# A change to a kernel

A Trainium2 kernel in raw Bass. Each change is traced through the code before it is run; then its result is given, and at the end why.

## The inputs

From the reference program:

~~~python
kernel_name = 'mk_gnn_preln_d2_gnn_r64_707eb5'
~~~

The reference program's inputs, by name, type and shape:

~~~text
x: float32 [100000, 32]
src: int32 [50000]
dst: int32 [50000]
edge_attr_2: float32 [50000, 2]
L0_gnn_weight: float32 [9, 32, 32]
L0_gnn_root_w: float32 [32, 32]
L0_gnn_root_b: float32 [32]
L1_gnn_W_gat: float32 [32, 256]
L1_gnn_att_src: float32 [8, 32]
L1_gnn_att_dst: float32 [8, 32]
L1_gnn_bias_gat: float32 [32]
L1_gnn_w1: float32 [32, 128]
L1_gnn_b1: float32 [128]
L1_gnn_w2: float32 [128, 32]
L1_gnn_b2: float32 [32]
L1_gnn_g1: float32 [32]
L1_gnn_be1: float32 [32]
L1_gnn_g2: float32 [32]
L1_gnn_be2: float32 [32]
~~~

## The kernel

This version passes the check below. Parts that the changes do not touch are left out, as marked.

~~~python
import concourse.bass as bass
from concourse import mybir
from concourse.alu_op_type import AluOpType as ALU
from contextlib import ExitStack
F32 = mybir.dt.float32
I32 = mybir.dt.int32
ACT = mybir.ActivationFunctionType
AX = mybir.AxisListType
N, E, F, H, HID, KS = 100000, 50000, 32, 8, 128, 9
P = 125
TN = N // P
NB, NJ, CE = 5, 5, 16
SE = NJ * CE
TE = NB * SE
NC = NB * NJ
CN = TN // NC
W = CE * F
G = CE // 4
GF = 4 * F
WT = G * P
# ... lines 21 to 27 stand in the diff
CREDIT = 4
class Uses:
    def __init__(self, depth=1):
        self.depth, self.base, self.n = depth, 0, 0
    def next(self):
        self.at = self.base + self.n
        self.room = self.at + CREDIT - min(self.n, self.depth - 1)
# ... lines 35 to 37 left out
    def loop(self, b, per):
        self.first = self.base + self.n
        self.base, self.n = self.first + b * per, 0
    def end(self, times, per):
        assert self.n == per, (self.n, per)
        self.base, self.n = self.first + times * per, 0
# ... lines 44 to 48 left out
def waves(name, before):
    out = []
    for w in range(NJ if name else 2):
        wave = {}
        for part, lag in (("n3", 2), ("n2", 1), ("n1", 0), ("e2", 1), ("e1", 0)):
# ... lines 54 to 57 left out
        out.append(wave)
# ... lines 59 to 63 left out
def gnn_program(nc, x, src, dst, edge_attr, w0, root_w, root_b, w_gat, att_src, att_dst, bias_gat,
# ... lines 65 to 73 left out
    edge_slots = lambda a: a.rearrange("(b p s) -> p b s", b=NB, p=P)
    with ExitStack() as ctx:
        sb = lambda name, shape, dt=F32: ctx.enter_context(nc.sbuf_tensor(name, shape, dt))
        ps = lambda name: ctx.enter_context(nc.psum_tensor(name, [128, 512], F32))
        sem = lambda name: ctx.enter_context(nc.semaphore(name))
# ... lines 79 to 86 left out
        basis = region2[:, 0:TE * KS]
        products = region2[:, TE * KS:TE * KS + 2 * KS * GF]
        w0_bd = region2[:, 5904:5904 + KS * GF]
        attr = region1[:, 0:800]
        hats = region1[:, 800:3200]
        row_f = region1[0:33, 3200:3200 + 2 * NB * P]
        row_s = region1[0:1, 4500:4500 + 2 * NB * P]
        whole = region1[0:33, 5800:5800 + NB * P]
        row_i = region1[0:1, 6500:6500 + 2 * NB * P].bitcast(I32)
        dst_i = region1[:, 7800:7800 + TE].bitcast(I32)
        dst_f = region1[:, 8200:8200 + TE]
# ... lines 98 to 100 left out
        ring = sb("ring", [128, NJ, W])
# ... lines 102 to 104 left out
        xT = sb("xT", [128, 3, WT]); hT = sb("hT", [128, 5, WT])
        sq = sb("sq", [128, 4, W]); hrow = sb("hrow", [128, 4, W])
        var = sb("var", [128, 4, CE]); std = sb("std", [128, 4, CE]); rstd = sb("rstd", [128, 4, CE])
        hid = sb("hid", [128, 4, WT])
        stage = sb("stage", [128, W])
        ident = sb("ident", [128, 128]); ident_bias = sb("ident_bias", [128, 128]); center = sb("center", [128, GF])
        root_bd = sb("root_bd", [128, GF])
        gat_bd = sb("gat_bd", [128, H * GF])
        base_bd = sb("base_bd", [128, GF])
        att_vec = sb("att_vec", [128, 2 * H])
        att_bd = sb("att_bd", [128, 4, 2 * H]); src_bd = sb("src_bd", [128, 4, H])
        w1_q = sb("w1_q", [128, 4, HID]); w2_c = sb("w2_c", [128, F])
        cols = sb("cols", [128, 8])
        ones = sb("ones", [128, 128])
        bias_row = sb("bias_row", [128, 2, W])
        g2_b = sb("g2_b", [128, F]); be2_b = sb("be2_b", [128, F])
        cont = sb("cont", [128, TE]); cont_next = sb("cont_next", [128, TE])
        head = sb("head", [128, TE]); tail = sb("tail", [128, TE])
        degree = sb("degree", [128, TE])
        scatter_to = sb("scatter_to", [128, TE], I32)
        row_cont = sb("row_cont", [33, NB * P]); row_pass = sb("row_pass", [33, NB * P])
        row_pass_back = sb("row_pass_back", [33, NB * P])
        tails = sb("tails", [128, NB * (F + 1)]); tails_row = sb("tails_row", [33, 1 + P])
        carry_in = sb("carry_in", [33, P]); carry_row = sb("carry_row", [128, P]); carry_last = sb("carry_last", [33, 1])
        carry = sb("carry", [128, NB * (F + 1)])
        next_i = sb("next_i", [128, NB], I32)
        rows = hid[:, :, :].rearrange("p t w -> p (t w)")
        a_tails, a_in, a_carry = rows[0:F + 1, 0:1 + NB * P], rows[0:F + 1, 640:640 + NB * P], rows[0:F + 1, 1280:1280 + NB * P]
        flat = nodes[:, :, :].rearrange("p j w -> p (j w)")
        s_tails, s_in, s_carry = flat[0:H, 0:1 + NB * P], flat[0:H, 640:640 + NB * P], flat[0:H, 1280:1280 + NB * P]
        T = [ps(f"T{i}") for i in range(2)]
# ... lines 136 to 141 stand in the diff
        index_in = [sem(f"index_in{j}") for j in range(NJ)]
        ring_used = sem("ring_used")
        ring_saved = [sem(f"ring_saved{j}") for j in range(NJ)]
        ring_filled = sem("ring_filled")
        nodes_in = [sem(f"nodes_in{j}") for j in range(NJ)]
        nodes_ready = sem("nodes_ready")
        base_ready = sem("base_ready")
        rows_used = sem("rows_used")
        nodes_out = [sem(f"nodes_out{j}") for j in range(NJ)]
        spare_zero = sem("spare_zero")
        t_ready = sem("t_ready"); t_done = sem("t_done")
        c_ready = sem("c_ready"); c_done = sem("c_done")
        v_ready = sem("v_ready"); v_done = sem("v_done")
        f_ready = sem("f_ready"); f_done = sem("f_done")
        sq_ready = sem("sq_ready"); var_ready = sem("var_ready"); std_ready = sem("std_ready")
        dve_step = sem("dve_step")
        tails_ready = sem("tails_ready"); carry_ready = sem("carry_ready")
        exp_ready = sem("exp_ready")
        cleared = sem("cleared")
        exp_in = sem("exp_in")
        softmax_done = sem("softmax_done")
        sum_ready = sem("sum_ready")
        row_ready = sem("row_ready")
        stage_ready = sem("stage_ready"); msgs_done = sem("msgs_done")
        block = ctx.enter_context(nc.Block())
        unit = lambda t, k: t[0:P, k, :]
        BOOT = 0
# ... lines 169 to 177 stand in the diff
                rows = of.rearrange("(b p j s) -> b p j s", b=NB, p=P, j=NJ)
# ... lines 179 to 190 stand in the diff
                load(root_bd[q, q], root_w)
                load(gat[q, :], w_gat)
                load(w1_q[q, t, :], w1)
                load(cols[q, 1:2], g1.rearrange("(f a) -> f a", a=1))
                load(cols[q, 2:3], be1.rearrange("(f a) -> f a", a=1))
            load(cols[:, 0:1], b1.rearrange("(f a) -> f a", a=1))
            load(w2_c[:, :], w2)
            for k, v in enumerate((att_src, att_dst)):
                load(att[:, k, :], v.rearrange("(a h) f -> a (h f)", a=1).to_broadcast([128, H * F]))
            for k, v in enumerate((g2, be2)):
                load((g2_b, be2_b)[k][0:P, :], v.rearrange("(a f) -> a f", a=1).to_broadcast([P, F]))
            for k, v in enumerate((bias_gat, b2)):
# ... lines 203 to 214 stand in the diff
                if more:
                    index_load(src, b + 1, j, (b + 1) * DMAS)
                sp.dma_start(spare_rows[bass.ds(c, 1), :, :].rearrange("a p w -> (a p) w"), stage[0:P, :]).then_inc(spare_zero, 16)
                sp.wait_ge(nodes_ready, c + 1)
                for to in (x1_rows, x1_plain):
                    sp.dma_start(to[:, bass.ds(c * 2 * W, 2 * W)], nodes[0:P, j, :]).then_inc(nodes_out[j], 16)
# ... lines 221 to 226 stand in the diff
            for j in range(NJ):
                a_chunk(NB - 1, j, False)
            for j in range(NJ):
                sp.wait_ge(nodes_out[j], NB * 32)
            def node_load(u, i):
                sp.dma_start(nodes[0:P, i, 0:W], x1_plain[:, bass.ds(u * W, W)]).then_inc(nodes_in[i], 16)
            def node_store(u, i, ready):
                sp.wait_ge(nodes_ready, ready)
                sp.dma_start(out_rows[:, bass.ds(u * W, W)], nodes[0:P, i, 0:W]).then_inc(nodes_out[i], 16)
# ... lines 236 to 243 left out
            def unit_turn(name, b, i):
# ... lines 245 to 247 left out
                if following and i < UNITS[following]:
                    sp.wait_ge(nodes_out[i], stored[name][i] + (b + 1) * 16)
                    node_load(FIRST[name] + (b + 1) * n + i if following == name else FIRST[following] + i, i)
            def base_save(c, j):
                sp.wait_ge(base_ready, c + 1)
                sp.dma_start(base_dst[bass.ds(c, 1), :, :].rearrange("a p w -> (a p) w"), nodes[0:P, j, W:2 * W]).then_inc(ring_saved[j], 16)
            def wave_moves(name, b, w, wave):
                if name == "B":
                    more = not isinstance(b, int) or b < NB - 1
                    index_load(dst if more else src, b + 1 if more else 0, w, (2 * NB + b + 1) * DMAS)
                    sp.dma_start(x1_dst[bass.ds(b * NJ + w, 1), :, :].rearrange("a p w -> (a p) w"), ring[0:P, w, :]).then_inc(ring_saved[w], 16)
# ... lines 259 to 284 left out
            def e_load(c, j):
                sp.dma_start(nodes[0:P, j, 0:W], x1_dst[bass.ds(c, 1), :, :].rearrange("a p w -> (a p) w")).then_inc(nodes_in[j], 16)
                sp.dma_start(nodes[0:P, j, W:2 * W], base_dst[bass.ds(c, 1), :, :].rearrange("a p w -> (a p) w")).then_inc(nodes_in[j], 16)
            for j in range(NJ):
                sp.wait_ge(nodes_out[j], OUT_DONE[j])
                sp.wait_ge(ring_saved[j], NB * 32)
            sp.wait_ge(softmax_done, 1)
            for j in range(NJ):
                e_load(j, j)
            with sp.Fori(0, NB - 1) as b:
                for j in range(NJ):
                    sp.wait_ge(rows_used, b * NJ + j + 1)
                    e_load((b + 1) * NJ + j, j)
            for j in range(NJ):
                sp.wait_ge(ring_dma[j], 5 * NB * DMAS)
        @block.gpsimd
        def _(pool):
            pool.memset(ident[:, :], 0.0).then_inc(boot_pe, 1)
            pool.memset(w0_bd[:, :], 0.0).then_inc(boot_pool, 1)
            pool.memset(root_bd[:, :], 0.0).then_inc(boot_pool, 1)
            pool.memset(w1_q[:, :, :], 0.0).then_inc(boot_pool, 1)
            pool.wait_ge(boot_pe, 1)
# ... lines 307 to 311 left out
            pool.iota(scatter_to[:, :], pattern=[[P * SE, NB], [1, SE]], base=N, channel_multiplier=SE).then_inc(boot_pool, 1)
            def gather(table, rows, j):
                pool.sem_inc(cleared, 1)
                for s in range(CE):
                    pool.indirect_dma_start(
                        out=ring[0:P, j, s * F:(s + 1) * F], out_offset=None, in_=table[:, :],
                        in_offset=bass.IndirectOffsetOnAxis(ap=index[0:P, j, s:s + 1], axis=0)).then_inc(ring_dma[j], 16)
# ... lines 319 to 328 left out
            with pool.Fori(0, NB) as b:
                for j in range(NJ):
                    pool.wait_ge(ring_filled, b * NJ + j + 1)
                    pool.sem_inc(cleared, 1)
                    for s in range(CE):
                        pool.indirect_dma_start(
                            out=x1_table[:, :], out_offset=bass.IndirectOffsetOnAxis(ap=index_out[0:P, j, s:s + 1], axis=0),
                            in_=ring[0:P, j, s * F:(s + 1) * F], in_offset=None, compute_op=ALU.add).then_inc(ring_dma[j], 16)
            for j in range(NJ):
                pool.wait_ge(ring_dma[j], 2 * NB * DMAS)
# ... lines 339 to 357 left out
            with pool.Fori(0, NB) as b:
                for j in range(NJ):
                    pool.wait_ge(ring_filled, NC + b * NJ + j + 1)
                    pool.sem_inc(cleared, 1)
                    for s in range(CE):
                        pool.indirect_dma_start(
                            out=out[:, :], out_offset=bass.IndirectOffsetOnAxis(ap=index_out[0:P, j, s:s + 1], axis=0),
                            in_=ring[0:P, j, s * F:(s + 1) * F], in_offset=None,
                            bounds_check=last_row, oob_is_err=False).then_inc(ring_dma[j], 16)
        @block.tensor
        def _(pe):
# ... lines 369 to 371 left out
            def transpose(rows, then=None):
                at, bank = tq.next()
                pe.wait_ge(t_done, tq.room)
                for g in range(G):
                    i = nc.tensor.transpose(T[bank][:, g * P:(g + 1) * P], rows[:, g * GF:(g + 1) * GF], ident[0:P, 0:P])
                    i.then_inc(t_ready, 1) if g == G - 1 else None
                return at
            def product(cols_T, right, n=GF, bias=None, t_at=None, frees=None):
                at, bank = cq.next()
                pe.wait_ge(c_done, cq.room)
                if t_at is not None:
                    pe.wait_ge(t_done, t_at + 1 + CREDIT)
                if bias is not None:
                    mm(C[bank][0:P, :], ones[:, 0:P], bias_row[:, bias, :], start=True, stop=True, skip_group_check=True)
                for g in range(G):
                    i = mm(C[bank][0:P, g * n:(g + 1) * n], cols_T[:, g * P:(g + 1) * P], right,
                           start=bias is None, stop=True, skip_group_check=True)
                    if g == 0 and frees is not None:
                        i.then_inc(frees, 1)
# ... lines 391 to 403 stand in the diff
                for t in quarters:
                    at, bank = fq.next()
                    pe.wait_ge(f_done, fq.room)
                    mm(V[4 - fq.depth + bank][:, 0:WT], w1_q[:, t, :], nT, start=True, stop=True).then_inc(f_ready, 1)
            def back(nT):
                at, bank = cq.next()
                pe.wait_ge(c_done, cq.room)
                mm(C[bank][0:P, :], ones[:, 0:P], bias_row[:, 1, :], start=True, stop=True, skip_group_check=True)
                for g in range(G):
                    mm(C[bank][0:P, g * GF:(g + 1) * GF], nT[:, g * P:(g + 1) * P], center[:, :], start=False, stop=True, skip_group_check=True)
# ... lines 414 to 419 left out
            def to_T(cols_T, right, t_at, bias=None, plus=None):
# ... lines 421 to 423 left out
                if plus is not None:
                    mm(T[bank][0:P, :], ident_bias[0:P + 1, 0:P], plus, start=True, stop=True, skip_group_check=True)
                else:
                    mm(T[bank][0:P, :], ones[:, 0:P], bias_row[:, bias, :], start=True, stop=True, skip_group_check=True)
                for g in range(G):
                    i = mm(T[bank][0:P, g * GF:(g + 1) * GF], cols_T[:, g * P:(g + 1) * P], right, start=False, stop=True, skip_group_check=True)
                i.then_inc(t_ready, 1)
            def values(j, g, pieces):
                for q in pieces:
                    at, bank = vq.next()
                    pe.wait_ge(v_done, vq.room)
                    mm(V[bank][0:P, 0:3 * GF], hT[:, HE[j], g * P:(g + 1) * P], w0_bd[:, q * 3 * GF:(q + 1) * 3 * GF],
                       start=True, stop=True).then_inc(v_ready, 1)
            st_t, st = {}, {}
            def a_wave(jx, jh, jv, b):
# ... lines 439 to 443 left out
                def center_rows(k):
                    if jx is not None:
                        if k == 0:
                            pe.wait_ge(ring_dma[jx], (b + 1) * DMAS)
# ... lines 448 to 496 left out
            def joins(m, n, tail_cols, carries_in):
                for half in (0, 1):
                    pe.wait_ge((tails_ready, carry_ready)[half], m + 1)
                    for bb in range(NB):
                        at, bank = tq.next()
                        pe.wait_ge(t_done, tq.room)
                        if half == 0:
                            nc.tensor.transpose(T[bank][0:n, 0:P], tail_cols[0:P, bb * n:(bb + 1) * n], ident[0:P, 0:P]).then_inc(t_ready, 1)
                        else:
                            nc.tensor.transpose(T[bank][0:P, 0:n], carries_in[:, bb * P:(bb + 1) * P], ident[0:n, 0:n]).then_inc(t_ready, 1)
            tq.restart()
            joins(0, F + 1, tails, a_carry)
            def wave_products(wave, loaded, gathered):
                t = {}
                if "n3" in wave:
                    pe.wait_ge(c_done, st["n2"] + 1 + CREDIT)
                    t["n3"] = transpose(unit(hrow, 2))
                if "n2" in wave:
                    pe.wait_ge(c_done, st["n1"] + 1 + CREDIT)
                    t["n2"] = transpose(unit(hrow, 1))
                if "n3" in wave:
                    pe.wait_ge(t_done, t["n3"] + 1 + CREDIT)
                    hidden(xT[:, 2, :])
                if "n2" in wave:
                    st["n2"] = product(hT[:, 1, :], base_bd[:, :], bias=0, t_at=t["n2"])
                if "n1" in wave:
                    pe.wait_ge(nodes_in[wave["n1"][1]], loaded(wave["n1"]))
                    t["n1"] = transpose(nodes[0:P, wave["n1"][1], 0:W])
                if "e2" in wave:
                    pe.wait_ge(c_done, st["e1"] + 1 + CREDIT)
# ... lines 527 to 532 stand in the diff
                    to_T(hT[:, 0, :], base_bd[:, :], bias=0, t_at=t["e2"])
                    product(hT[:, 0, :], att_bd[:, :, :].rearrange("f t h -> f (t h)"), n=8 * H)
# ... lines 535 to 542 stand in the diff
            def wave_block(name, before, b):
                for wave in waves(name, before):
                    wave_products(wave, lambda unit_of: loads[unit_of[1]] + (b + 1) * 16,
                                  ({"B": 2, "D": 3}.get(name, 0) * NB + b + 1) * DMAS)
            before = None
            for name in "CBD":
                per = PER[name]
# ... lines 550 to 583 left out
            def e_block(x_block, y_block):
# ... lines 585 to 607 left out
                if x:
# ... lines 609 to 611 left out
                    nc.tensor.transpose(T[bank][:, 0:P], tails[0:P, 0:128], ident[0:P, 0:P]).then_inc(t_ready, 1)
                if y:
                    back(xT[:, 2, :])
                if x:
# ... lines 616 to 618 left out
                    nc.tensor.transpose(T[bank][0:P, 0:128], carry_row[:, :], ident[:, :]).then_inc(t_ready, 1)
# ... lines 620 to 627 left out
        def _(act):
# ... lines 629 to 631 left out
            act.wait_ge(boot_dve, 4)
            def evac(to, rows=128, width=WT, func=ACT.Copy, **kw):
                at, bank = tq.next()
                act.wait_ge(t_ready, at + 1)
                nc.scalar.activation(to, T[bank][0:rows, 0:width], func, **kw).then_inc(t_done, 1)
            def square(k, rows=None):
# ... lines 638 to 641 left out
                nc.scalar.activation(unit(sq, k), rows, ACT.Square).then_inc(sq_ready, 1)
            def root(k):
                at, _ = nq.next()
                act.wait_ge(var_ready, at + 1)
                nc.scalar.activation(unit(std, k), unit(var, k), ACT.Sqrt, scale=1.0 / F, bias=cols[0:P, 3:4]).then_inc(std_ready, 1)
            def hidden(quarters=range(4)):
                for t in quarters:
                    at, bank = fq.next()
                    act.wait_ge(f_ready, at + 1)
                    nc.scalar.activation(hid[:, t, :], V[4 - fq.depth + bank][:, 0:WT], ACT.Relu, bias=cols[:, 0:1]).then_inc(f_done, 1)
            def affine():
                evac(xT[:, 2, :], func=ACT.Identity, scale=cols[:, 1:2], bias=cols[:, 2:3])
            def a_wave(jx, jh):
                x, h = jx is not None, jh is not None
                if h: evac(hT[:, HE[jh], :]); evac(hT[:, 1, :]); root(2)
                if x: evac(xT[:, 0, :]); square(0)
                if h: evac(nodes[0:P, jh, 0:W], rows=P, width=W); evac(hT[:, 2, :])
                if x: root(0); evac(xT[:, 1, :]); square(1)
                if h:
                    evac(nodes[0:P, jh, W:2 * W], rows=P, width=W)
                    act.wait_ge(t_done, tq.at + 1 + CREDIT)
                    act.sem_inc(nodes_ready, 1)
                if x: root(1); evac(xT[:, 2, :]); square(2)
            def a_block(first, last=False):
                for w in range(2 if last else NJ):
                    a_wave(None if last else w, None if first and w == 0 or last and w == 1 else (w - 1) % NJ)
# ... lines 668 to 671 left out
                a_block(False)
                tq.end(NB - 1, 8 * NJ); cq.end(NB - 1, 3 * NJ); nq.end(NB - 1, 3 * NJ)
            a_block(False, True)
            def joins(n, to_rows):
                for bb in range(NB):
                    evac(to_rows[:, 1 + bb * P:1 + (bb + 1) * P], rows=n, width=P)
                for bb in range(NB):
# ... lines 679 to 688 stand in the diff
                    if "n1" in wave: evac(xT[:, 1, :])
# ... lines 690 to 695 stand in the diff
                            evac(nodes[0:P, wave["e2"][1], W:2 * W], rows=P, width=W)
# ... lines 697 to 704 stand in the diff
                per = PER[name]
                tq.restart(); cq.restart(); fq.restart()
                wave_block(name, before)
                with act.Fori(0, NB - 1) as b:
                    tq.loop(b, per["t"]); cq.loop(b, per["c"]); fq.loop(b, per["f"]); nq.loop(b, per["n"])
                    wave_block(name, name)
                    tq.end(NB - 1, per["t"]); cq.end(NB - 1, per["c"]); fq.end(NB - 1, per["f"]); nq.end(NB - 1, per["n"])
# ... lines 712 to 723 left out
            def e_block(x_block, y_block):
                x, y = x_block is not None, y_block is not None
                if x:
                    x_stage(x_block * NJ)
                    evac(hT[:, DIFF_T[0], :])
                for j in range(NJ):
# ... lines 730 to 732 left out
                    if y:
                        act.wait_ge(sum_ready, y_block * NJ + j + 1)
                        square(2, unit(hrow, 1))
                    if y2: hidden((0, 1))
                    if y2 and j > 1: root(3)
                    if y: root(2)
                    if y2: hidden((2, 3))
                    if more: evac(hT[:, DIFF_T[j + 1], :])
                    if y2: square(3)
                if y: affine(); hidden(); root(3)
                if x: evac(tails_row[0:F, 1:1 + P], rows=F, width=P)
                if y: square(3)
                if x: evac(carry[0:P, 0:F], rows=P, width=F)
                if y: root(3)
# ... lines 747 to 754 left out
        def _(dve):
            v = nc.vector
            steps = Uses()
            R = NB * P
            tq, cq, vq, nq, rq = Uses(2), Uses(2), Uses(4), Uses(), Uses(2)
            slots = lambda a: a.rearrange("p (s f) -> p s f", f=F)
            wide = lambda a: a.unsqueeze(2).to_broadcast([P, CE, F])
            def step(i):
                at, _ = steps.next()
                i.then_inc(dve_step, 1)
                dve.wait_ge(dve_step, at + 1)
# ... lines 766 to 786 stand in the diff
                step(v.tensor_tensor(tmp, gat[:, :], att[:, k, :], ALU.mult))
                step(v.tensor_reduce(att_vec[:, k * H:(k + 1) * H], heads(tmp), AX.X, ALU.add))
            for t in range(4):
                q = slice(t * F, (t + 1) * F)
                v.tensor_copy(att_bd[q, t, :], att_vec[q, :])
                v.tensor_copy(src_bd[q, t, :], att_vec[q, 0:H])
            mean = hrow[:, 1, 0:H]
            step(v.tensor_reduce(mean, heads(gat[:, :]), AX.X, ALU.add))
            step(v.tensor_scalar(mean, mean, 1.0 / F, None, ALU.mult))
            step(v.tensor_tensor(heads(tmp), heads(gat[:, :]), mean.unsqueeze(2).to_broadcast([128, H, F]), ALU.subtract))
            for t in range(4):
                q = slice(t * F, (t + 1) * F)
                i = v.tensor_scalar(gat_bd[q, :].rearrange("p (h t o) -> p h t o", h=H, t=4)[:, :, t, :], heads(hrow[q, 0, 0:H * F]),
                                    1.0 / H, None, ALU.mult)
            step(i)
            step(v.tensor_reduce(base_bd[:, :], gat_bd[:, :].rearrange("p (h c) -> p c h", h=H), AX.X, ALU.add))
            v.tensor_tensor(base_bd[:, :], base_bd[:, :], center[:, :], ALU.add)
            m1 = hrow[:, 2, 0:1]
            step(v.tensor_reduce(m1, w2_c[:, :], AX.X, ALU.add))
            step(v.tensor_scalar(m1, m1, 1.0 / F, None, ALU.mult))
            v.tensor_tensor(w2_c[:, :], w2_c[:, :], m1.to_broadcast([128, F]), ALU.subtract)
            for k in range(2):
                m2 = hrow[0:1, 2, 1 + k:2 + k]
                step(v.tensor_reduce(m2, bias_row[0:1, k, 0:F], AX.X, ALU.add))
                step(v.tensor_scalar(m2, m2, 1.0 / F, None, ALU.mult))
                step(v.tensor_tensor(bias_row[0:1, k, 0:F], bias_row[0:1, k, 0:F], m2.to_broadcast([1, F]), ALU.subtract))
# ... lines 813 to 860 stand in the diff
                dve.wait_ge(sq_ready, at + 1)
                v.tensor_reduce(unit(var, k), slots(unit(sq, k)), AX.X, ALU.add).then_inc(var_ready, 1)
                return at
            def scale_of(k, at):
                dve.wait_ge(std_ready, at + 1)
                step(v.reciprocal(unit(rstd, k), unit(std, k)))
# ... lines 867 to 870 left out
            def relu_rows(k, at):
                _, rows = bank_ready()
                scale_of(k, at)
                v.scalar_tensor_tensor(out=slots(unit(hrow, k)), in0=slots(rows), scalar=0.0, in1=wide(unit(rstd, k)),
                                       op0=ALU.max, op1=ALU.mult).then_inc(c_done, 1)
            def rows_over_std(k, at):
                at_c, rows = bank_ready()
                scale_of(k, at)
                v.tensor_tensor(slots(unit(hrow, k)), slots(rows), wide(unit(rstd, k)), ALU.mult).then_inc(c_done, 1)
                return at_c
            def scan_block(rows, b):
                here = bass.ds(b * SE, SE)
                feature = rows[0:P, :].rearrange("p (t f) -> p t f", f=F)
                dve.wait_ge(msgs_done, rq.at + 1 + CREDIT)
                for f in range(F):
                    i = v.tensor_tensor_scan(feature[:, here, f], cont[0:P, here], feature[:, here, f], 0.0, ALU.mult, ALU.add)
                step(i)
                return feature
            def join_rows(tails_in, joined_in, out_rows_, n, op, forward=True):
# ... lines 890 to 892 left out
                if forward:
                    step(v.tensor_tensor(joined_in, tails_in[:, 0:R], row_cont[0:n, :], ALU.mult))
                    v.tensor_tensor_scan(out_rows_, row_pass[0:n, :], joined_in, 0.0, ALU.mult, op).then_inc(carry_ready, 1)
                else:
                    v.memset(joined_in[:, R - 1:R], 0.0)
                    step(v.tensor_tensor(joined_in[:, 0:R - 1], tails_in[:, 2:R + 1], row_cont[0:n, 1:R], ALU.mult))
                    v.tensor_tensor_scan(out_rows_[:, ::-1], row_pass_back[0:n, ::-1], joined_in[:, ::-1], 0.0, ALU.mult, op).then_inc(carry_ready, 1)
# ... lines 900 to 902 left out
            def a_wave(x, cv):
                pending = []
                def products_of(g):
                    rq.next()
                    dve.wait_ge(msgs_done, rq.room)
                    for q in range(3):
                        at, bank = vq.next()
                        dve.wait_ge(v_ready, at + 1)
                        to = (g % 2) * KS * GF + q * 3 * GF
                        v.tensor_tensor(products[0:P, to:to + 3 * GF].rearrange("p (k o) -> p k o", o=F),
                                        V[bank][0:P, 0:3 * GF].rearrange("p (k o) -> p k o", o=F),
                                        basis[0:P, bass.ds((cv * G + g) * 4 * KS + q * 12, 12)].unsqueeze(2).to_broadcast([P, 12, F]),
                                        ALU.mult).then_inc(v_done, 1)
                    pending.append((g, at))
                def sum_of():
                    g, at = pending.pop(0)
                    dve.wait_ge(v_done, at + 1 + CREDIT)
                    v.tensor_reduce(msgs[0:P, bass.ds(cv * W + g * GF, GF)],
                                    products[0:P, (g % 2) * KS * GF:(g % 2 + 1) * KS * GF].rearrange("p (k c) -> p c k", k=KS),
                                    AX.X, ALU.add).then_inc(msgs_done, 1)
# ... lines 923 to 934 left out
            def a_block(b, first, last=False):
                for w in range(2 if last else NJ):
                    a_wave(not last, None if first and w < 2 else b * NJ + w - 2)
                    if w == 1 and not first:
# ... lines 939 to 949 left out
            v.tensor_copy(tails[0:P, :].rearrange("p (b f) -> p b f", f=F + 1)[:, :, 0:F],
                          msgs[0:P, :].rearrange("p (b s f) -> p b s f", b=NB, f=F)[:, :, SE - 1, :])
            step(v.tensor_tensor_scan(degree[0:P, :], cont[0:P, :], ones[0:P, 0:1].to_broadcast([P, TE]), 0.0, ALU.mult, ALU.add))
            v.memset(a_tails[:, 0:1], 0.0)
            v.tensor_copy(tails[0:P, :].rearrange("p (b f) -> p b f", f=F + 1)[:, :, F], by_block(degree)[:, :, SE - 1]).then_inc(tails_ready, 1)
            tq.base += 8 * NC
            join_rows(a_tails, a_in, a_carry, F + 1, ALU.add)
            masked_degree = hrow[0:P, 0, 0:TE]
            step(v.tensor_tensor(masked_degree.rearrange("p (b s) -> p b s", b=NB), by_block(head),
                                 block_carry[:, :, F:F + 1].to_broadcast([P, NB, SE]), ALU.mult))
            step(v.tensor_tensor(degree[0:P, :], degree[0:P, :], masked_degree, ALU.add))
# ... lines 961 to 968 stand in the diff
            heads_of = lambda a: a[0:P, :].rearrange("p (h t) -> p h t", h=H)
            def logits_dst(c):
                now = bass.ds(c * CE, CE)
                v.tensor_copy(diff[0:P, bass.ds(c * W, W)], unit(hrow, 0))
                _, rows = bank_ready()
                logits = rows[:, 0:2 * H * CE].rearrange("p (s h) -> p h s", h=2 * H)
                step(v.tensor_copy(heads_of(beta)[:, :, now], logits[:, H:2 * H, :]))
                own = heads_of(self_logit)[:, :, now]
                v.tensor_tensor(own, logits[:, 0:H, :], heads_of(beta)[:, :, now], ALU.add).then_inc(c_done, 1)
                dve.wait_ge(c_done, cq.at + 1 + CREDIT)
                step(v.scalar_tensor_tensor(out=own, in0=own, scalar=SLOPE, in1=own, op0=ALU.mult, op1=ALU.max))
            def logits_src(c):
                now = bass.ds(c * CE, CE)
                v.tensor_tensor(diff[0:P, bass.ds(c * W, W)], unit(hrow, 0), diff[0:P, bass.ds(c * W, W)], ALU.subtract)
                _, rows = bank_ready()
                bt = heads_of(beta)[:, :, now]
                v.tensor_tensor(bt, rows[:, 0:H * CE].rearrange("p (s h) -> p h s", h=H), bt, ALU.add).then_inc(c_done, 1)
                dve.wait_ge(c_done, cq.at + 1 + CREDIT)
                step(v.scalar_tensor_tensor(out=bt, in0=bt, scalar=SLOPE, in1=bt, op0=ALU.mult, op1=ALU.max))
                step(v.tensor_tensor(bt, bt, heads_of(self_logit)[:, :, now], ALU.subtract))
            st = {}
            def wave_rows(name, b, w, wave):
                if name == "C":
                    c = b * NJ + w
                    dve.wait_ge(ring_dma[w], NB * DMAS + b * DMAS)
                    to = ring[0:P, w, :]
                    step(v.tensor_tensor(slots(to), carry[0:P, bass.ds(b * (F + 1), F)].unsqueeze(1).to_broadcast([P, CE, F]),
                                         wide(head[0:P, bass.ds(c * CE, CE)]), ALU.mult))
                    step(v.tensor_tensor(to, to, msgs[0:P, bass.ds(c * W, W)], ALU.add))
                    v.tensor_tensor(slots(to), slots(to), wide(degree[0:P, bass.ds(c * CE, CE)]), ALU.mult)
                    v.tensor_copy(index_out[0:P, w, :], scatter_to[0:P, bass.ds(c * CE, CE)]).then_inc(ring_filled, 1)
# ... lines 1000 to 1074 left out
            def x_products(c, g, pending):
                rq.next()
                dve.wait_ge(msgs_done, rq.room)
                for q in range(2):
                    at, bank = vq.next()
                    dve.wait_ge(v_ready, at + 1)
                    to = (g % 2) * H * GF + q * 512
                    v.tensor_tensor(weighted[0:P, to:to + 512].rearrange("p (h t o) -> p h t o", h=4, t=4),
                                    VE[bank][0:P, :].rearrange("p (h t o) -> p h t o", h=4, t=4),
                                    heads_of(beta)[:, 4 * q:4 * q + 4, bass.ds(c * CE + 4 * g, 4)].unsqueeze(3).to_broadcast([P, 4, 4, F]),
                                    ALU.mult).then_inc(v_done, 1)
                pending.append((g, at))
            def x_sum(c, pending):
                g, at = pending.pop(0)
                dve.wait_ge(v_done, at + 1 + CREDIT)
                v.tensor_reduce(diff[0:P, bass.ds(c * W + g * GF, GF)],
                                weighted[0:P, (g % 2) * H * GF:(g % 2 + 1) * H * GF].rearrange("p (h c) -> p c h", h=H),
                                AX.X, ALU.add).then_inc(msgs_done, 1)
            def e_block(x_block, y_block):
                x, y = x_block is not None, y_block is not None
                pending, spreads = [], {}
                def y_sum(j):
# ... lines 1097 to 1103 left out
                    v.tensor_tensor(unit(hrow, 1), unit(hrow, 1), nodes[0:P, j, W:2 * W], ALU.add).then_inc(sum_ready, 1)
                def y_norm(j):
                    scale_of(2, spreads["sum"])
                    v.tensor_tensor(slots(unit(hrow, NORMED[j % 2])), slots(unit(hrow, 1)), wide(unit(rstd, 2)), ALU.mult).then_inc(row_ready, 1)
                def y_finish(j):
                    dve.wait_ge(ring_dma[j], (4 * NB + y_block) * DMAS)
# ... lines 1110 to 1127 left out
                if x:
                    feature = scan_block(diff, x_block)
                    v.tensor_copy(tails[0:P, 0:F].rearrange("p (a f) -> p a f", a=1),
                                  feature[:, bass.ds(x_block * SE + SE - 1, 1), :]).then_inc(tails_ready, 1)
                if y:
                    y_finish(NJ - 2)
                if x:
# ... lines 1135 to 1138 left out
                    v.tensor_tensor_scan(carry_row[0:F, :], row_pass[0:F, bass.ds(x_block * P, P)], carry_in[0:F, :], carry_last[0:F, 0:1],
                                         ALU.mult, ALU.add).then_inc(carry_ready, 1)
# ... lines 1141 to 1160 left out
def kernel(**inputs):
# ... lines 1162 to 1166 left out
    for name in _INS:
        a = np.ascontiguousarray(inputs[name])
        arrays[f"in_{name}"] = a
        args.append(nc.dram_tensor(f"in_{name}", a.shape, mybir.dt.from_np(a.dtype), kind="ExternalInput").ap())
# ... lines 1171 to 1174 left out
~~~

## The check

Each version is built for the chip and then run in the instruction-level simulator with its race detector on. The run must end, and the outputs must be finite and agree with the reference within bounds. A version can fail by a data race, a semaphore race, a deadlock, NaN or inf, wrong values, a read of memory that it has not written, or a refusal by the build. The simulator fills memory that was never written with NaN and refuses most reads of bytes that still belong to an earlier tile. The race detector takes semaphore waits and drains, with what follows from them, as order. Queue order serves between TensorE's matmuls and transposes, except in the row-tile case below; on another engine it does not order a compute instruction's write after an earlier compute instruction's read, whatever the distance. It also counts as data races, when nothing orders them, two engines on one PSUM bank and 32-partition quadrant, reads included; two matmuls from different row tiles of one tiling mode into one bank and quadrant; and two Pool instructions in which different Q7 cores both read or both write the same 16 partitions, the cores being counted from each operand's start partition. A wait on an engine's compute instruction covers its earlier compute instructions. Most reads of SBUF or PSUM bytes last written under another tensor's name are refused, padding included.

## Change 1, to the kernel above

~~~diff
--- before.py
+++ after.py
@@ -21,7 +21,7 @@
 EPS = 1e-5
 SLOPE = 0.2
 DMAS = 16 * CE
-N_BOOT = 2 + 6 * 4 + 2 + 2 + 2 + 3 + 2 + 2
+N_BOOT = 6 * 4 + 2 + 2 + 2 + 3
 UNITS = {"C": 4, "B": 3, "D": 3}
 FIRST = {"C": 0, "B": 20, "D": 35}
 OUT_DONE = [NB * 32 + 16 * NB * sum(j < n for n in UNITS.values()) for j in range(NJ)]
@@ -136,6 +136,7 @@
         C = [ps(f"C{i}") for i in range(2)]
         V = [ps(f"V{i}") for i in range(4)]
         VE = [V[0], V[1], C[1], T[1]]
+        edges_in = sem("edges_in"); ends_in = sem("ends_in")
         boot_dma = sem("boot_dma"); boot_pool = sem("boot_pool"); boot_dve = sem("boot_dve")
         boot_pe = sem("boot_pe"); boot_act = sem("boot_act")
         ring_dma = [sem(f"ring_dma{j}") for j in range(NJ)]
@@ -169,9 +170,9 @@
         @block.sync
         def _(sp):
             n = [0]
-            def load(to, frm, **kw):
-                sp.dma_start(to, frm, **kw).then_inc(boot_dma, 16)
-                n[0] += 1
+            def load(to, frm, done=None, **kw):
+                sp.dma_start(to, frm, **kw).then_inc(done or boot_dma, 16)
+                n[0] += done is None
             def index_load(of, b, j, done):
                 if done is not None:
                     sp.wait_ge(ring_dma[j], done)
@@ -179,12 +180,18 @@
                 sp.dma_start(index[0:P, j, :], rows[b, :, j, :] if isinstance(b, int) else rows[bass.ds(b, 1), :, j, :]).then_inc(index_in[j], 16)
             for j in range(NJ):
                 index_load(src, 0, j, None)
-            load(dst_i[0:P, :].rearrange("p (b s) -> p b s", b=NB), edge_slots(dst))
-            load(attr[0:P, :].rearrange("p (b s) -> p b s", b=NB), edge_attr.rearrange("(b p s) a -> p b (s a)", b=NB, p=P))
+            load(dst_i[0:P, :].rearrange("p (b s) -> p b s", b=NB), edge_slots(dst), edges_in)
+            load(attr[0:P, :].rearrange("p (b s) -> p b s", b=NB), edge_attr.rearrange("(b p s) a -> p b (s a)", b=NB, p=P), edges_in)
             for j in range(NJ):
                 sp.dma_start(nodes[0:P, j, :], x_rows[:, j * 2 * W:(j + 1) * 2 * W]).then_inc(nodes_in[j], 16)
+            sp.wait_ge(boot_dve, 1)
+            ends = dst.rearrange("(c s) -> s c", s=SE)
+            load(row_i[0:1, 0:NB * P], ends[0:1, :], ends_in, allow_slow_non_contiguous=True)
+            load(row_i[0:1, NB * P:2 * NB * P], ends[SE - 1:SE, :], ends_in, allow_slow_non_contiguous=True)
+            first = ends[0, :].rearrange("(b p) -> p b", b=NB)
+            load(next_i[0:P - 1, :], first[1:P, :], ends_in, allow_slow_non_contiguous=True)
+            load(next_i[P - 1:P, 0:NB - 1], first[0:1, 1:NB], ends_in, allow_slow_non_contiguous=True)
             sp.wait_ge(boot_pool, 3)
-            sp.wait_ge(boot_dve, 1)
             for t in range(4):
                 q = slice(t * F, (t + 1) * F)
                 load(w0_bd[q, :].rearrange("f (k t o) -> f k t o", k=KS, t=4)[:, :, t, :], w0.rearrange("k f o -> f k o"))
@@ -203,12 +210,6 @@
                 load(bias_row[0:1, k, 0:F], v.rearrange("(a f) -> a f", a=1))
             load(nodes[P:P + 1, :, :].rearrange("a j (s f) -> a (j s) f", f=F),
                  root_b.rearrange("(a b f) -> a b f", a=1, b=1).to_broadcast([1, NJ * 2 * CE, F]))
-            ends = dst.rearrange("(c s) -> s c", s=SE)
-            load(row_i[0:1, 0:NB * P], ends[0:1, :], allow_slow_non_contiguous=True)
-            load(row_i[0:1, NB * P:2 * NB * P], ends[SE - 1:SE, :], allow_slow_non_contiguous=True)
-            first = ends[0, :].rearrange("(b p) -> p b", b=NB)
-            load(next_i[0:P - 1, :], first[1:P, :], allow_slow_non_contiguous=True)
-            load(next_i[P - 1:P, 0:NB - 1], first[0:1, 1:NB], allow_slow_non_contiguous=True)
             assert n[0] == N_BOOT, n[0]
             def a_chunk(b, j, more):
                 c = b * NJ + j
@@ -221,6 +222,7 @@
                 if more:
                     sp.wait_ge(nodes_out[j], (b + 1) * 32)
                     sp.dma_start(nodes[0:P, j, :], x_rows[:, bass.ds((c + NJ) * 2 * W, 2 * W)]).then_inc(nodes_in[j], 16)
+            sp.wait_ge(boot_dve, 2)
             with sp.Fori(0, NB - 1) as b:
                 for j in range(NJ):
                     a_chunk(b, j, True)
@@ -391,13 +393,13 @@
                 i.then_inc(c_ready, 1)
                 return at
             pe.wait_ge(boot_pool, 6)
-            pe.wait_ge(boot_dma, 16 * N_BOOT)
             pe.wait_ge(boot_dve, 2)
-            nc.tensor.transpose(T[0][:, 0:GF], root_bd[:, :], ident[:, :]).then_inc(boot_pe, 1)
             for m in range(2):
                 for q, (lo, hi) in enumerate(((0, 4 * P), (4 * P, NB * P))):
                     mm(V[2 * m + q][0:33, 0:hi - lo], ones[0:1, 0:33], row_s[0:1, m * NB * P + lo:m * NB * P + hi],
                        start=True, stop=True).then_inc(boot_pe, 1)
+            pe.wait_ge(boot_dma, 16 * N_BOOT)
+            nc.tensor.transpose(T[0][:, 0:GF], root_bd[:, :], ident[:, :]).then_inc(boot_pe, 1)
             pe.wait_ge(boot_dve, 4)
             pe.wait_ge(t_done, CREDIT)
             def hidden(nT, quarters=range(4)):
@@ -527,6 +529,9 @@
                     t["e2"] = transpose(unit(hrow, 0))
                 if "n1" in wave:
                     st["n1"] = product(xT[:, 1, :], center[:, :], t_at=t["n1"])
+                if "e1" in wave:
+                    pe.wait_ge(ring_dma[wave["e1"][1]], gathered)
+                    t["e1"] = transpose(unit(ring, wave["e1"][1]))
                 if "n3" in wave:
                     back(xT[:, 2, :])
                 if "e2" in wave and wave["e2"][0] == "B":
@@ -535,8 +540,6 @@
                 elif "e2" in wave:
                     product(hT[:, 0, :], src_bd[:, :, :].rearrange("f t h -> f (t h)"), n=4 * H, t_at=t["e2"])
                 if "e1" in wave:
-                    pe.wait_ge(ring_dma[wave["e1"][1]], gathered)
-                    t["e1"] = transpose(unit(ring, wave["e1"][1]))
                     st["e1"] = product(xT[:, 0, :], center[:, :], t_at=t["e1"], frees=ring_used)
             pe.wait_ge(v_done, 12 * NC + CREDIT)
             loads = [NB * 16] * NJ
@@ -679,10 +682,12 @@
                     evac(carry[0:P, bb * n:(bb + 1) * n], rows=P, width=n)
             tq.restart()
             joins(F + 1, a_tails)
+            late = []
             def wave_block(name, before):
                 for wave in waves(name, before):
                     if "n3" in wave: affine()
                     if "n2" in wave: evac(hT[:, 1, :])
+                    if late: root(late.pop())
                     if "e2" in wave: root(0)
                     if "n3" in wave: hidden()
                     if "n2" in wave: square(2)
@@ -690,6 +695,7 @@
                     if "e2" in wave: evac(hT[:, 0, :])
                     if "n2" in wave: root(2)
                     if "n1" in wave: square(1); root(1)
+                    if "e1" in wave: evac(xT[:, 0, :])
                     if "n3" in wave: square(3)
                     if "e2" in wave:
                         if wave["e2"][0] == "B":
@@ -697,8 +703,8 @@
                             act.wait_ge(t_done, tq.at + 1 + CREDIT)
                             act.sem_inc(base_ready, 1)
                         cq.next()
-                    if "e1" in wave: evac(xT[:, 0, :])
-                    if "n3" in wave: root(3)
+                    if "n3" in wave and "e1" in wave: root(3)
+                    elif "n3" in wave: late.append(3)
                     if "e1" in wave: square(0)
             before = None
             for name in "CBD":
@@ -766,21 +772,66 @@
             dve.sem_inc(c_done, CREDIT)
             dve.sem_inc(v_done, CREDIT)
             dve.sem_inc(msgs_done, CREDIT)
-            for a, value in ((ones, 1.0), (gat_bd, 0.0), (center, 0.0), (att_bd, 0.0), (src_bd, 0.0), (bias_row, 0.0),
+            v.memset(bias_row[:, :, :], 0.0)
+            v.memset(next_i[:, :], -1).then_inc(boot_dve, 1)
+            for a, value in ((ones, 1.0), (gat_bd, 0.0), (center, 0.0), (att_bd, 0.0), (src_bd, 0.0),
                              (stage, 0.0), (cont, 0.0), (cont_next, 0.0), (row_cont, 0.0), (row_pass, 0.0),
                              (row_pass_back, 0.0), (tails_row, 0.0), (carry_last, 0.0), (tails, 0.0), (carry_row, 0.0)):
-                v.memset(a[:, :] if len(a.shape) == 2 else a[:, :, :], value)
-            v.memset(next_i[:, :], -1).then_inc(boot_dve, 1)
-            dve.wait_ge(boot_dve, 1)
+                i = v.memset(a[:, :] if len(a.shape) == 2 else a[:, :, :], value)
+            step(i)
             for t in range(4):
                 q = slice(t * F, (t + 1) * F)
                 i = v.memset(center[q, q], 1.0 / F)
             step(i)
             dve.wait_ge(boot_pool, 6)
+            step(v.tensor_tensor(center[:, :], ident[:, :], center[:, :], ALU.subtract))
+            dve.wait_ge(ends_in, 64)
+            v.tensor_copy(row_s, row_i[0:1, :]).then_inc(boot_dve, 1)
+            dve.wait_ge(edges_in, 32)
+            u = attr[0:P, :]
+            hat = hats[0:P, :].rearrange("p (k t a) -> p a k t", a=2, k=3)
+            of = lambda k: hats[0:P, k * 2 * TE:(k + 1) * 2 * TE]
+            step(v.tensor_scalar(u, u, 1.0, 0.0, ALU.min, ALU.max))
+            v.tensor_scalar(of(0), u, -2.0, 1.0, ALU.mult, ALU.add)
+            v.tensor_scalar(of(1), u, 0.5, None, ALU.subtract)
+            step(v.tensor_scalar(of(2), u, 1.0, 2.0, ALU.subtract, ALU.mult))
+            v.tensor_scalar(of(0), of(0), 0.0, None, ALU.max)
+            v.tensor_scalar(of(2), of(2), 1.0, 0.0, ALU.add, ALU.max)
+            step(v.scalar_tensor_tensor(out=of(1), in0=of(1), scalar=-1.0, in1=of(1), op0=ALU.mult, op1=ALU.max))
+            step(v.tensor_scalar(of(1), of(1), -2.0, 1.0, ALU.mult, ALU.add))
+            for k in range(KS):
+                i = v.tensor_tensor(basis[0:P, :].rearrange("p (g k t) -> p g k t", k=KS, t=4)[:, :, k, :],
+                                    hat[:, 0, k // 3, :].rearrange("p (g t) -> p g t", t=4),
+                                    hat[:, 1, k % 3, :].rearrange("p (g t) -> p g t", t=4), ALU.mult)
+            step(i)
+            step(v.tensor_copy(dst_f[0:P, :], dst_i[0:P, :]))
+            blocks = lambda a: a[0:P, :].rearrange("p (b s) -> p b s", b=NB)
+            d = blocks(dst_f)
+            same = (d[:, :, 1:SE], d[:, :, 0:SE - 1])
+            v.tensor_tensor(blocks(cont)[:, :, 1:SE], *same, ALU.is_equal)
+            v.tensor_tensor(blocks(cont_next)[:, :, 0:SE - 1], *same, ALU.is_equal)
+            v.tensor_tensor(blocks(head), d, d[:, :, 0:1].to_broadcast([P, NB, SE]), ALU.is_equal)
+            v.tensor_tensor(blocks(tail), d, d[:, :, SE - 1:SE].to_broadcast([P, NB, SE]), ALU.is_equal)
+            nxt, on, spare = hrow[0:P, 0, 0:NB], hrow[0:P, 1, 0:TE], hrow[0:P, 2, 0:TE]
+            v.tensor_copy(nxt, next_i[0:P, :])
+            step(v.tensor_copy(spare, scatter_to[0:P, :]))
+            step(v.tensor_copy(on, cont_next[0:P, :]))
+            step(v.tensor_tensor(on.rearrange("p (b s) -> p b s", b=NB)[:, :, SE - 1], d[:, :, SE - 1], nxt, ALU.is_equal))
+            step(v.tensor_tensor(spare, spare, dst_f[0:P, :], ALU.subtract))
+            step(v.tensor_tensor(spare, spare, on, ALU.mult))
+            step(v.tensor_tensor(spare, spare, dst_f[0:P, :], ALU.add))
+            v.tensor_copy(scatter_to[0:P, :], spare)
+            dve.wait_ge(boot_pe, 5)
+            for m in range(2):
+                v.tensor_copy(row_f[:, m * NB * P:m * NB * P + 4 * P], V[2 * m][0:33, 0:4 * P])
+                i = v.tensor_copy(row_f[:, m * NB * P + 4 * P:(m + 1) * NB * P], V[2 * m + 1][0:33, 0:P])
+            step(i)
+            v.tensor_tensor(row_cont[:, 1:R], row_f[:, 1:R], row_f[:, R:2 * R - 1], ALU.is_equal)
+            step(v.tensor_tensor(whole, row_f[:, 0:R], row_f[:, R:2 * R], ALU.is_equal))
+            v.tensor_tensor(row_pass[:, 1:R], row_cont[:, 1:R], whole[:, 0:R - 1], ALU.mult)
+            v.tensor_tensor(row_pass_back[:, 0:R - 1], row_cont[:, 1:R], whole[:, 1:R], ALU.mult)
             dve.wait_ge(boot_dma, 16 * N_BOOT)
             v.memset(cols[:, 3:4], EPS)
-            step(v.tensor_tensor(center[:, :], ident[:, :], center[:, :], ALU.subtract))
-            v.tensor_copy(row_s, row_i[0:1, :]).then_inc(boot_dve, 1)
             tmp = hrow[:, 0, 0:H * F]
             heads = lambda a: a.rearrange("p (h f) -> p h f", f=F)
             for k in range(2):
@@ -813,48 +864,8 @@
             for k in range(2):
                 i = v.tensor_copy(bias_row[0:1, k, F:W].rearrange("p (s f) -> p s f", f=F),
                                   bias_row[0:1, k, 0:F].unsqueeze(1).to_broadcast([1, CE - 1, F]))
-            step(v.tensor_copy(dst_f[0:P, :], dst_i[0:P, :]))
-            blocks = lambda a: a[0:P, :].rearrange("p (b s) -> p b s", b=NB)
-            d = blocks(dst_f)
-            same = (d[:, :, 1:SE], d[:, :, 0:SE - 1])
-            v.tensor_tensor(blocks(cont)[:, :, 1:SE], *same, ALU.is_equal)
-            v.tensor_tensor(blocks(cont_next)[:, :, 0:SE - 1], *same, ALU.is_equal)
-            v.tensor_tensor(blocks(head), d, d[:, :, 0:1].to_broadcast([P, NB, SE]), ALU.is_equal)
-            v.tensor_tensor(blocks(tail), d, d[:, :, SE - 1:SE].to_broadcast([P, NB, SE]), ALU.is_equal)
-            nxt, on, spare = hrow[0:P, 0, 0:NB], hrow[0:P, 1, 0:TE], hrow[0:P, 2, 0:TE]
-            v.tensor_copy(nxt, next_i[0:P, :])
-            step(v.tensor_copy(spare, scatter_to[0:P, :]))
-            step(v.tensor_copy(on, cont_next[0:P, :]))
-            step(v.tensor_tensor(on.rearrange("p (b s) -> p b s", b=NB)[:, :, SE - 1], d[:, :, SE - 1], nxt, ALU.is_equal))
-            step(v.tensor_tensor(spare, spare, dst_f[0:P, :], ALU.subtract))
-            step(v.tensor_tensor(spare, spare, on, ALU.mult))
-            step(v.tensor_tensor(spare, spare, dst_f[0:P, :], ALU.add))
-            v.tensor_copy(scatter_to[0:P, :], spare)
             dve.wait_ge(boot_pe, 6)
-            v.tensor_copy(root_bd[:, :], T[0][:, 0:GF])
-            for m in range(2):
-                v.tensor_copy(row_f[:, m * NB * P:m * NB * P + 4 * P], V[2 * m][0:33, 0:4 * P])
-                i = v.tensor_copy(row_f[:, m * NB * P + 4 * P:(m + 1) * NB * P], V[2 * m + 1][0:33, 0:P])
-            step(i)
-            v.tensor_tensor(row_cont[:, 1:R], row_f[:, 1:R], row_f[:, R:2 * R - 1], ALU.is_equal)
-            step(v.tensor_tensor(whole, row_f[:, 0:R], row_f[:, R:2 * R], ALU.is_equal))
-            v.tensor_tensor(row_pass[:, 1:R], row_cont[:, 1:R], whole[:, 0:R - 1], ALU.mult)
-            v.tensor_tensor(row_pass_back[:, 0:R - 1], row_cont[:, 1:R], whole[:, 1:R], ALU.mult)
-            step(v.tensor_scalar(attr[0:P, :], attr[0:P, :], 1.0, 0.0, ALU.min, ALU.max))
-            hat = hats[0:P, :].rearrange("p (a k t) -> p a k t", a=2, k=3)
-            for a in range(2):
-                for k in range(3):
-                    u = attr[0:P, :].rearrange("p (t a) -> p a t", a=2)[:, a, :]
-                    i = v.tensor_scalar(hat[:, a, k, :], u, 0.5 * k, None, ALU.subtract)
-            step(i)
-            step(v.scalar_tensor_tensor(out=hats[0:P, :], in0=hats[0:P, :], scalar=-1.0, in1=hats[0:P, :], op0=ALU.mult, op1=ALU.max))
-            step(v.tensor_scalar(hats[0:P, :], hats[0:P, :], -2.0, 1.0, ALU.mult, ALU.add))
-            step(v.tensor_scalar(hats[0:P, :], hats[0:P, :], 0.0, None, ALU.max))
-            for k in range(KS):
-                i = v.tensor_tensor(basis[0:P, :].rearrange("p (g k t) -> p g k t", k=KS, t=4)[:, :, k, :],
-                                    hat[:, 0, k // 3, :].rearrange("p (g t) -> p g t", t=4),
-                                    hat[:, 1, k % 3, :].rearrange("p (g t) -> p g t", t=4), ALU.mult)
-            step(i)
+            step(v.tensor_copy(root_bd[:, :], T[0][:, 0:GF]))
             v.memset(var[:, :, :], 0.0).then_inc(boot_dve, 2)
             def spread(k):
                 at, _ = nq.next()
@@ -961,8 +972,8 @@
             step(v.tensor_scalar(degree[0:P, :], degree[0:P, :], 1.0, None, ALU.max))
             step(v.reciprocal(degree[0:P, :], degree[0:P, :]))
             def finish_rows(x1_part, to, at, signal):
+                at_c = rows_over_std(3, at)
                 v.tensor_tensor(slots(x1_part), slots(x1_part), be2_b[0:P, :].unsqueeze(1).to_broadcast([P, CE, F]), ALU.add)
-                at_c = rows_over_std(3, at)
                 dve.wait_ge(c_done, at_c + 1 + CREDIT)
                 step(v.tensor_tensor(slots(unit(hrow, 3)), slots(unit(hrow, 3)), g2_b[0:P, :].unsqueeze(1).to_broadcast([P, CE, F]), ALU.mult))
                 v.tensor_tensor(to, x1_part, unit(hrow, 3), ALU.add).then_inc(signal, 1)
~~~

### Trace

**Step 1. Hunks in order.**
- `N_BOOT` loses three 2s.
- Two semaphores appear, `edges_in` and `ends_in`.
- `load` takes an optional semaphore and counts only the loads without one.
- The `dst_i` and `attr` loads go on `edges_in`. The four `row_i`/`next_i` loads move up, onto `ends_in`, behind `boot_dve` 1.
- SP waits for `boot_dve` 2 before the chunk loop.
- PE issues four `mm` into `V[0..3]` before the boot transpose into `T[0]`.
- In `wave_products` the e1 transpose (ring, T bank) moves ahead of `back` and the e2 products.
- On ACT the e1 `evac` moves up, and `root(3)` of a wave without e1 goes to `late`.
- DVE setup is reordered, and `hats` gets a new layout and formulas.
- In `finish_rows` the `be2_b` add comes after `rows_over_std`.

**Step 2. Boot DMA counts.** The loop issues six loads for each of four t, which is 24. Then come `b1` and `w2` (2), `att` (2), `g2_b`/`be2_b` (2), `bias_row` (2) and the `nodes` row (1). The total is 33, and `24 + 2 + 2 + 2 + 3` is 33. `edges_in` gets 2 × 16 = 32, and DVE waits 32. `ends_in` gets 4 × 16 = 64, and DVE waits 64. Each wait needs its whole total, which the Trainium skill's DMA page requires for data to have landed.

**Step 3. Is `boot_dve` 1 early enough for what SP then loads?** `v.memset(bias_row...)` precedes `v.memset(next_i...).then_inc(boot_dve, 1)` on DVE, so a wait on the second covers both. The other load targets shown are zeroed by Pool (`boot_pool` 3) or not cleared by DVE. `stage`, read by `spare_rows`, is cleared later. `sp.wait_ge(boot_dve, 2)` needs the `row_s` copy, which follows `step(i)` of the memsets. Closed.

**Step 4. Can the boot waits cycle?** DVE reaches `row_s` after `boot_pool` 6 and `ends_in` 64. SP issues the ends after `boot_dve` 1 alone. PE waits for `boot_pool` 6 and `boot_dve` 2, then issues the four `mm`. `boot_pe` is 1 from Pool plus 4, so DVE's wait for 5 is met before the transpose. PE's `boot_dma` wait depends on SP loads that do not wait for PE. After the transpose `boot_pe` is 6, and DVE copies `T[0]`. `boot_dve` ends at 1 + 1 + 2 = 4. Could 5 include the transpose in place of an `mm`? The transpose is issued last, and PE matmuls complete in program order. Could Pool's increment be missing? PE starts behind `boot_pool` 6, and Pool's later increments follow `pool.wait_ge(boot_pe, 1)`. No cycle and no ambiguous increment.

**Step 5. PSUM in boot.** While DVE reads `V[0..3]`, PE may write only `T[0]`, another bank. PE's next writes follow `pe.wait_ge(boot_dve, 4)`, after those reads.

**Step 6. DVE setup hazards.** `center` is zeroed, `step(i)` waits, its blocks are set and stepped, and the subtraction follows `boot_pool` 6. The regions are disjoint: `attr` 0–800, `hats` 800–3200, `row_f` 3200–4450, `row_s` 4500–5750, `whole` 5800–6425, `row_i` 6500–7750, `dst_i` 7800–8200, `dst_f` 8200–8600. `hrow` is now scratch for `nxt`, `on` and `spare` before `tmp`, `mean` and `m1`. Is the write of `hrow` after `v.tensor_copy(scatter_to[0:P, :], spare)` ordered? That copy has no step of its own, but the `step(i)` after the `row_f` copies covers it. The `row_pass` writes are covered by later steps, the last being `root_bd`'s, and consumers sit behind `boot_dve` 4. The places of `gat` and `att` are in lines left out, so an overlap with the reordered work cannot be judged.

**Step 7. Hat values.** With u clipped to [0, 1], the old form is max(0, 1 − 2|u − k/2|). k = 0 gives max(0, 1 − 2u), written as −2u + 1 then max 0. k = 1 gives 1 − 2|u − 0.5|, which is never negative, so the missing max changes nothing. k = 2 gives (u − 1)·2 + 1, then max 0. `of(k)` is 800 columns in (t a) order, and the view `"p (k t a) -> p a k t"` matches that. Each dependent write of `of(0)`, `of(1)`, `of(2)` comes after a step, and `basis` reads after the last one. Values agree.

**Step 8. T order in the waves.** PE issues n3, n2, n1, e2, e1, then `to_T` for B. ACT takes `affine` (n3), n2, n1, e2, e1, then the base evacuation. The orders agree. `tq.at` at the `base_ready` wait is the base item, since it is the last evacuation. `xT[:, 0, :]` is rewritten only after this e1's `t_ready`, and that transpose follows the previous e1 product on PE, so write after read holds. The C order (n2, n1, n3, e2, e1) is the same on both sides.

**Step 9. Can PE's earlier wait on the gather lock?** The gather for wave w of block b needs an index loaded by SP at wave w of block b−1, five waves back, and releases of the ring from that wave. A base save for slot w comes one wave after w, still four waves ahead. At B wave 0 the gather follows the C scatters, hence C's `ring_filled`. DVE may be held in C wave 4 by that wave's `root(3)`, which is now in B wave 0. ACT reaches it after `affine`, needing only PE's n3 transpose; PE issues that before its ring wait. It needs `c_done` of n2, which DVE signals ahead of n3 because `bank_ready` follows the C order. Pool's lines 339 to 357 are unseen; nothing printed closes a cycle.

**Step 10. `late` and its counts.** If C has no e1 (its wave lines are left out), n3 units 0, 1, 2 fall in waves 2, 3, 4, and unit 3 in wave 0 of the next block. The first block leaves one entry. The `Fori` body pops one at its head and leaves one at its end, so `nq.end` sees the same count each trip. B's first wave pops the last. B and D waves with e1 keep `root(3)` in place. The root sequence is the same as before: `root(3)` still precedes the next wave's `root(0)`. The next `square(3)` follows the late root, so `sq` 3 is safe. PE's next n1 product may need the n3 bank freed, which needs the late root, but ACT's two preceding evacuations use transposes issued before that product. This closes on the printed order.

**Step 11. `finish_rows`.** The wait on `c_done` no longer covers the `be2_b` add. Does anything cover it before `v.tensor_tensor(to, x1_part, ...)`? The `step` on the `g2_b` multiply is issued after the add on the same engine, and its wait covers earlier instructions. `hrow` 3 is still behind `at_c`. The add now starts later than before, so its input is at least as ready.

**Step 12. Weighing.** No fault was found in the printed lines. The riskiest new access is the last add's read of `x1_part` just after its rewrite, closed by the `step` on the `g2_b` multiply. Next is the deferred `root(3)`, closed by its pop ahead of `root(0)` and by PE's transposes preceding its ring wait. The remaining doubt is in the unseen placement of `gat`/`att` and the unseen Pool and DVE wave lines. The forecast is a pass.

Verdict before the run: it passes the check (chance of passing: 85 in 100).

### Result

The version passed the check.

## Why change 1 passed

A near version failed with a data race:

~~~text
RaceCondition: Single-core race (core 0)
READ(stage) without proper synchronization with prior op WRITE(stage) which is DVE instruction #8, but this READ is only synchronized with DVE instructions through #2. The current op is SDMA packets on HWDGE queue of SP (qSPDynamicHW) engines 0,1,2,3,4 (#50 on engine 0).
Prior Instruction I-8792 : DVE Memset out=[dt.float32@stage_set:[[512, 128], [1, 512]]] mode=Const constant=0 
[cut]
~~~

From that version to this one:

~~~diff
--- before.py
+++ after.py
@@ -223,4 +223,5 @@
                     sp.wait_ge(nodes_out[j], (b + 1) * 32)
                     sp.dma_start(nodes[0:P, j, :], x_rows[:, bass.ds((c + NJ) * 2 * W, 2 * W)]).then_inc(nodes_in[j], 16)
+            sp.wait_ge(boot_dve, 2)
             with sp.Fori(0, NB - 1) as b:
                 for j in range(NJ):
~~~

`stage` could most easily have broken. `a_chunk` reads it in the SP DMA from `stage[0:P, :]` to `spare_rows`, and DVE clears it in `(stage, 0.0)`. In the kernel before the change, the `next_i` memset with `.then_inc(boot_dve, 1)` came after the whole memset list, so SP's `wait_ge(boot_dve, 1)` covered `stage`. The change moves that increment ahead of the list so the end loads start early. The memsets now run `bias_row`, `next_i`, `ones`, `gat_bd`, `center`, `att_bd`, `src_bd`, `stage`: `next_i` is #2 and `stage` is #8.

The near version lacks only `sp.wait_ge(boot_dve, 2)`. Its message fits exactly: the SP read is synchronized through DVE #2, the write is #8. In the passing version that wait needs the `row_s` copy, which DVE issues after `step(i)` has waited for the last memset of the list. Only one `boot_dve` increment precedes it, so the value 2 cannot be met early. The wait cannot lock either: SP has already issued the `ends_in` loads that the copy needs.

The deciding rule is in the task's check: a semaphore wait on an engine's compute instruction covers it and its earlier compute instructions, and nothing else orders SP after DVE here. The Trainium skill's overview likewise says engines synchronize only through semaphores.

On a chip. No chip run of this version is shown, and a pass in the simulator leaves that open.

The trace in hindsight. The forecast was right. Step 3 decided it: it saw that "`stage`, read by `spare_rows`, is cleared later" and closed it with `sp.wait_ge(boot_dve, 2)`. The last step's weighing left that place out and ranked the `finish_rows` read first. The recounts hold: 33 boot loads, 32 on `edges_in`, 64 on `ends_in`, 4 on `boot_dve`, and the region bounds in step 6. Step 6 (the place of `gat` and `att`), step 9 (the Pool lines) and step 10 (whether C waves have e1) rested on left-out lines. The pass settles these doubts for the simulator only.

To carry over. When a semaphore increment is moved earlier in an engine's stream to release one consumer, list every other access that the old wait on it covered, and check that each whose writer now comes after the increment gets a later wait reaching its own writer.
